# A change to a kernel

A Trainium2 kernel in Tile for eight cores. Each change is traced through the code before it is run; then its result is given, and at the end why.

## The inputs

From the reference program:

~~~python
kernel_name = 'mk_conv_seq_d1_conv_nchw256_40551f'
~~~

The reference program's inputs, by name, type and shape, before any split over the cores:

~~~text
x: bfloat16 [16, 256, 96, 96]
L0_conv_prototypes: bfloat16 [1, 16, 256]
L0_conv_pos_embed: bfloat16 [1, 256, 64, 64]
L0_conv_q_w: bfloat16 [256, 256]
L0_conv_q_b: bfloat16 [256]
L0_conv_k_w: bfloat16 [256, 256]
L0_conv_k_b: bfloat16 [256]
L0_conv_v_w: bfloat16 [256, 256]
L0_conv_v_b: bfloat16 [256]
L0_conv_out_w: bfloat16 [256, 256]
L0_conv_out_b: bfloat16 [256]
L0_conv_dw_w: bfloat16 [256, 1, 3, 3]
L0_conv_bn_g: bfloat16 [256]
L0_conv_bn_b: bfloat16 [256]
L0_conv_bn_mean: bfloat16 [256]
L0_conv_bn_var: bfloat16 [256]
L0_conv_gn_g: bfloat16 [256]
L0_conv_gn_b: bfloat16 [256]
~~~

## The kernel

This version passes the check below.

~~~python
import numpy as np
import ml_dtypes
import concourse.bass as bass
from concourse import mybir
from concourse.expressions_rust import smax, smin
from concourse.libnrt import PhysicalAddress
from concourse.replica_groups import get_dma_mask_from_physical, logical_to_physical_core_id
BF = mybir.dt.bfloat16
F32 = mybir.dt.float32
ACT = mybir.ActivationFunctionType
ALU = mybir.AluOpType
AX = mybir.AxisListType
ET = mybir.EngineType
NCORES = 8
B, C, H, W, P = 16, 256, 96, 96, 16
HW = H * W
NA = 2
SR = H // NCORES
SP_ = SR * W
NS = 4
EPS = 1e-5
SCALE = C ** -0.5
def input_shard_spec():
    return {}
def _consts():
    ident = np.eye(128, dtype=np.float32)
    s0 = np.zeros((128, 98), np.float32)
    s1 = np.zeros((128, 98), np.float32)
    for w in range(96):
        s0[w, w + 1] = 1
        s1[w, w] = 1
    u6 = np.zeros((128, 96), np.float32)
    for w in range(96):
        k, r = divmod(w, 3)
        for j, v in {0: ((2 * k - 1, 1), (2 * k, 5)), 1: ((2 * k, 3), (2 * k + 1, 3)),
                     2: ((2 * k + 1, 5), (2 * k + 2, 1))}[r]:
            u6[min(max(j, 0), 63), w] += v
    e = np.zeros((128, 2, 192), np.float32)
    mo = np.zeros((128, 2), np.float32)
    for j in range(2):
        for r in range(4):
            dy = r - j
            for p in range(P):
                if 0 <= dy <= 2:
                    e[dy * 3 + 0, j, r * 16 + p] = 1
                    e[dy * 3 + 1, j, 64 + r * 16 + p] = 1
                    e[dy * 3 + 2, j, 128 + r * 16 + p] = 1
                if dy == 1:
                    mo[64 + r * 16 + p, j] = 1
    cb = np.concatenate([ident, s0, s1, u6, e.reshape(128, 384)], axis=1).astype(ml_dtypes.bfloat16)
    blk = np.kron(np.eye(4, dtype=np.float32), np.ones((32, 32), np.float32)) / (32.0 * HW)
    cf = np.concatenate([blk, mo], axis=1).astype(np.float32)
    m = np.ones((8, 14), np.float32)
    m[0, 0] = 0
    m[7, 13] = 0
    return cb, cf, m
def kernel(tc, ins, outs):
    nc = tc.nc
    out = outs[0]
    x = ins["x"]
    I = {k[len("L0_conv_"):]: v for k, v in ins.items() if k.startswith("L0_conv_")}
    cbn, cfn, mn = _consts()
    cb_d = nc.inline_tensor(cbn, name="cst_b")
    cf_d = nc.inline_tensor(cfn, name="cst_f")
    m_d = nc.inline_tensor(mn, name="cst_m")
    from contextlib import ExitStack
    with ExitStack() as es:
        sb = es.enter_context(tc.sbuf_pool(name="sb", bufs=1))
        wk = es.enter_context(tc.sbuf_pool(name="wk", bufs=2))
        pcv = es.enter_context(tc.psum_pool(name="pcv", bufs=2))
        py = es.enter_context(tc.psum_pool(name="py", bufs=2))
        pm = es.enter_context(tc.psum_pool(name="pm", bufs=2))
        pid = nc.sync.partition_id()
        slots = [sb.tile([128, HW], BF, name=f"slot{k}") for k in range(NS)]
        xB = [sb.tile([128, 2, HW], BF, name=f"xB{j}") for j in range(2)]
        xA = [sb.tile([128, 2, 14, W], BF, name=f"xA{b}") for b in range(NA)]
        stx = [sb.tile([128, 4], F32, name=f"stx{b}") for b in range(NA)]
        rst = [sb.tile([128, 8, 4], F32, name=f"rst{b}") for b in range(NA)]
        plm = sb.tile([96, SR * 16], BF, name="plm")
        PLB = sb.tile([96, 8, SR * 16], BF, name="PLB")
        cb = sb.tile([128, cbn.shape[1]], BF, name="cb")
        cf = sb.tile([128, cfn.shape[1]], F32, name="cf")
        mA = sb.tile([96, 14], F32, name="mA")
        prot = sb.tile([16, C], BF, name="prot")
        kw = sb.tile([128, 2, C], BF, name="kw")
        qw = sb.tile([128, 2, C + 1], BF, name="qw")
        vw = sb.tile([128, 2, C], BF, name="vw")
        ow = sb.tile([128, 2, C], BF, name="ow")
        dwr = sb.tile([128, 2, 9], BF, name="dwr")
        obr = sb.tile([1, C], BF, name="obr")
        posA = sb.tile([128, 2, 10, 64], BF, name="posA")
        names = ["k_b", "v_b", "bn_g", "bn_b", "bn_mean", "bn_var", "gn_g", "gn_b"]
        vc = sb.tile([128, len(names), 2], BF, name="vc")
        ident, S0, S1, U6 = cb[:, 0:128], cb[0:96, 128:226], cb[0:96, 226:324], cb[0:64, 324:420]
        E = [cb[0:9, 420 + 192 * j:612 + 192 * j] for j in range(2)]
        blk, mo = cf[:, 0:128], [cf[:, 128 + j:129 + j] for j in range(2)]
        xr = x.rearrange("b (h p) r w -> b p h r w", p=128)
        posr = I["pos_embed"].rearrange("o (h p) i j -> (o p) h i j", p=128)
        w2 = lambda n: I[n].rearrange("(h p) e -> p h e", p=128)
        v2 = lambda n: I[n].rearrange("(h p) -> p h", p=128)
        nc.sync.dma_start(out=prot[:], in_=I["prototypes"][0])
        nc.sync.dma_start(out=kw[:], in_=w2("k_w"))
        nc.sync.dma_start(out=qw[:, :, 0:C], in_=w2("q_w"))
        nc.scalar.dma_start(out=cb[:], in_=cb_d[:, :])
        with nc.allow_non_contiguous_dma("vectors"):
            nc.gpsimd.dma_start(out=qw[:, :, C], in_=v2("q_b"))
            for i, n in enumerate(names):
                nc.gpsimd.dma_start(out=vc[:, i, :], in_=v2(n))
            nc.gpsimd.dma_start(out=obr[:], in_=I["out_b"].rearrange("(o c) -> o c", o=1))
            nc.scalar.dma_start(out=dwr[:], in_=I["dw_w"].rearrange("(h p) o a b -> p h (o a b)", p=128))
        def load_strip(b):
            top = smax(pid * SR - 1, 0)
            bot = smin(pid * SR + SR, H - 1)
            nc.sync.dma_start(out=xA[b][:, :, 1:13, :], in_=xr[b][:, :, bass.ds(pid * SR, SR), :])
            nc.sync.dma_start(out=xA[b][:, :, 0:1, :], in_=xr[b][:, :, bass.ds(top, 1), :])
            nc.sync.dma_start(out=xA[b][:, :, 13:14, :], in_=xr[b][:, :, bass.ds(bot, 1), :])
        nc.sync.dma_start(out=posA[:, :, 1:9, :], in_=posr[:, :, bass.ds(pid * 8, 8), :])
        nc.sync.dma_start(out=posA[:, :, 0:1, :], in_=posr[:, :, bass.ds(smax(pid * 8 - 1, 0), 1), :])
        nc.sync.dma_start(out=posA[:, :, 9:10, :], in_=posr[:, :, bass.ds(smin(pid * 8 + 8, 63), 1), :])
        load_strip(0)
        nc.scalar.dma_start(out=vw[:], in_=w2("v_w"))
        nc.scalar.dma_start(out=ow[:], in_=w2("out_w"))
        nc.scalar.dma_start(out=cf[:], in_=cf_d[:, :])
        nc.sync.dma_start(out=mA[:], in_=m_d[bass.ds(pid, 1), :].broadcast_to([96, 14]))
        load_strip(1)
        for j in range(2):
            for hf in range(2):
                eng = nc.gpsimd if j == 0 else nc.vector
                eng.memset(xB[j][:, hf, :].bitcast(F32), 0.0)
        for j in range(2):
            bsrc = xr.rearrange("b p h r w -> b p h (r w)")[bass.ds(smin(pid * 2 + j, B - 1), 1)]
            for q in range(4):
                cs = slice(q * 24 * W, (q + 1) * 24 * W)
                nc.sync.dma_start(out=xB[j][:, :, cs], in_=bsrc[0][:, :, cs] if False else bsrc[:, :, :, cs].rearrange("o p h f -> (o p) h f"),
                                  cond=pid > 0)
        def rsqrt(v, n, tag):
            I32 = mybir.dt.int32
            y = wk.tile([128, n], F32, name="ry" + tag)
            t = wk.tile([128, n], F32, name="rt" + tag)
            nc.vector.tensor_scalar(out=y[:].bitcast(I32), in0=v.bitcast(I32), scalar1=1, scalar2=None, op0=ALU.arith_shift_right)
            nc.vector.tensor_scalar(out=y[:].bitcast(I32), in0=y[:].bitcast(I32), scalar1=-1.0, scalar2=float(0x5F3759DF), op0=ALU.mult, op1=ALU.add)
            for _ in range(3):
                nc.vector.tensor_tensor(out=t[:], in0=y[:], in1=y[:], op=ALU.mult)
                nc.vector.scalar_tensor_tensor(out=t[:], in0=t[:], scalar=-0.5, in1=v, op0=ALU.mult, op1=ALU.mult)
                nc.vector.scalar_tensor_tensor(out=y[:], in0=t[:], scalar=1.5, in1=y[:], op0=ALU.add, op1=ALU.mult)
            return y
        ones = sb.tile([1, 128], BF, name="ones")
        nc.vector.memset(ones[:], 1.0)
        kb_bc = sb.tile([128, 2, 16], BF, name="kb_bc")
        vb_bc = sb.tile([128, 2, 128], BF, name="vb_bc")
        for h in range(2):
            nc.vector.tensor_copy(out=kb_bc[:, h, :], in_=vc[:, 0, h:h + 1].broadcast_to([128, 16]))
            nc.vector.tensor_copy(out=vb_bc[:, h, :], in_=vc[:, 1, h:h + 1].broadcast_to([128, 128]))
        protT = sb.tile([128, 2, 16], BF, name="protT")
        for h in range(2):
            t = pm.tile([128, 16], BF, name="pm")
            nc.tensor.transpose(t[:], prot[:, h * 128:(h + 1) * 128], ident[0:16, 0:16])
            nc.vector.tensor_copy(out=protT[:, h, :], in_=t[:])
        Msb = sb.tile([128, 2, C + 1], BF, name="Msb")
        for h in range(2):
            t = pm.tile([128, C + 1], F32, name="pm")
            for d in range(2):
                nc.tensor.matmul(t[:], lhsT=kw[:, d, h * 128:(h + 1) * 128], rhs=qw[:, d, :], start=d == 0, stop=d == 1)
            nc.vector.tensor_copy(out=Msb[:, h, :], in_=t[:])
        AT = sb.tile([128, 2, 16], BF, name="AT")
        a0 = sb.tile([1, 16], BF, name="a0")
        for h in range(3):
            n, cs = (128, slice(h * 128, (h + 1) * 128)) if h < 2 else (1, slice(C, C + 1))
            t = pm.tile([128, 16], F32, name="pm")
            for d in range(2):
                nc.tensor.matmul(t[0:n, :], lhsT=Msb[:, d, cs], rhs=protT[:, d, :], start=d == 0, stop=False)
            for d in range(2):
                nc.tensor.matmul(t[0:n, :], lhsT=qw[:, d, cs], rhs=kb_bc[:, d, :], start=False, stop=d == 1)
            nc.vector.tensor_scalar(out=AT[:, h, :] if h < 2 else a0[:], in0=t[0:n, :], scalar1=SCALE, scalar2=None, op0=ALU.mult)
        t = pm.tile([64, 10, 16], F32, name="pm")
        for i in range(10):
            for h in range(2):
                nc.tensor.matmul(t[:, i, :], lhsT=posA[:, h, i, :], rhs=AT[:, h, :], start=h == 0, stop=False)
            nc.tensor.matmul(t[:, i, :], lhsT=ones[:, 0:64], rhs=a0[:], start=False, stop=True)
        GA = sb.tile([64, 160], BF, name="GA")
        nc.vector.tensor_copy(out=GA[:], in_=t[:].rearrange("p i q -> p (i q)"))
        t = pm.tile([96, 160], F32, name="pm")
        nc.tensor.matmul(t[:], lhsT=U6, rhs=GA[:], start=True, stop=True)
        t6 = sb.tile([96, 5, 2, 16], F32, name="t6")
        nc.vector.tensor_scalar(out=t6[:].rearrange("p a b q -> p (a b q)"), in0=t[:], scalar1=1.0 / 36, scalar2=None, op0=ALU.mult)
        t3 = sb.tile([96, 4, 16], F32, name="t3")
        nc.vector.tensor_scalar(out=t3[:], in0=t6[:, 1:5, 0, :], scalar1=3.0, scalar2=None, op0=ALU.mult)
        PLA = sb.tile([96, 15, 16], F32, name="PLA")
        plv = PLA[:].rearrange("p (k r) q -> p k r q", r=3)
        nc.vector.scalar_tensor_tensor(out=plv[:, :, 0, :], in0=t6[:, :, 0, :], scalar=5.0, in1=t6[:, :, 1, :], op0=ALU.mult, op1=ALU.add)
        nc.vector.scalar_tensor_tensor(out=plv[:, :, 1, :], in0=t6[:, :, 1, :], scalar=5.0, in1=t6[:, :, 0, :], op0=ALU.mult, op1=ALU.add)
        nc.vector.scalar_tensor_tensor(out=plv[:, 0:4, 2, :], in0=t6[:, 0:4, 1, :], scalar=3.0, in1=t3[:], op0=ALU.mult, op1=ALU.add)
        nc.vector.tensor_copy(out=plm[:], in_=PLA[:, 1:13, :].rearrange("p r q -> p (r q)"))
        owT = sb.tile([128, 2, C], BF, name="owT")
        for d in range(2):
            t = pm.tile([128, 2, 128], BF, name="pm")
            for c in range(2):
                nc.tensor.transpose(t[:, c, :], ow[:, c, d * 128:(d + 1) * 128], ident)
            nc.scalar.copy(out=owT[:, d, :], in_=t[:].rearrange("p c q -> p (c q)"))
        M2 = sb.tile([128, 2, C], BF, name="M2")
        for h in range(2):
            t = pm.tile([128, C], F32, name="pm")
            for d in range(2):
                nc.tensor.matmul(t[:], lhsT=vw[:, d, h * 128:(h + 1) * 128], rhs=owT[:, d, :], start=d == 0, stop=d == 1)
            nc.scalar.copy(out=M2[:, h, :], in_=t[:])
        t = pm.tile([128, C], F32, name="pm")
        protR = sb.tile([128, 2, 8, 16], BF, name="protR")
        for h in range(2):
            nc.vector.tensor_copy(out=protR[:, h], in_=protT[:, h:h + 1, :].broadcast_to([128, 8, 16]))
        for d in range(2):
            nc.tensor.matmul(t[:], lhsT=protR[:, d].rearrange("p a q -> p (a q)"), rhs=M2[:, d, :], start=d == 0, stop=False)
        for d in range(2):
            nc.tensor.matmul(t[:], lhsT=vb_bc[:, d, :], rhs=owT[:, d, :], start=False, stop=False)
        nc.tensor.matmul(t[:], lhsT=ones[:], rhs=obr[:], start=False, stop=True)
        VR = sb.tile([128, C], F32, name="VR")
        nc.vector.tensor_copy(out=VR[:], in_=t[:])
        vf = sb.tile([128, len(names), 2], F32, name="vf")
        nc.vector.tensor_copy(out=vf[:], in_=vc[:])
        inv = sb.tile([128, 2], F32, name="inv")
        beta = sb.tile([128, 2], F32, name="beta")
        nc.vector.tensor_scalar(out=inv[:], in0=vf[:, 5, :], scalar1=EPS, scalar2=None, op0=ALU.add)
        nc.vector.tensor_tensor(out=inv[:], in0=rsqrt(inv[:], 2, "2")[:], in1=vf[:, 2, :], op=ALU.mult)
        nc.vector.tensor_tensor(out=beta[:], in0=inv[:], in1=vf[:, 4, :], op=ALU.mult)
        nc.vector.tensor_tensor(out=beta[:], in0=vf[:, 3, :], in1=beta[:], op=ALU.subtract)
        dws = sb.tile([128, 2, 9], BF, name="dws")
        dwT = sb.tile([9, C], BF, name="dwT")
        for h in range(2):
            nc.vector.tensor_scalar(out=dws[:, h, :], in0=dwr[:, h, :], scalar1=inv[:, h:h + 1], scalar2=None, op0=ALU.mult)
            t = pm.tile([9, 128], BF, name="pm")
            nc.tensor.transpose(t[:], dws[:, h, :], ident)
            nc.vector.tensor_copy(out=dwT[:, h * 128:(h + 1) * 128], in_=t[:])
        W1, W2, WO = [], [], []
        for j in range(2):
            w1 = sb.tile([128, C], BF, name=f"w1_{j}")
            wo2 = sb.tile([128, C], BF, name=f"w2_{j}")
            t = pm.tile([128, 2, C], F32, name="pm")
            nc.tensor.matmul(t[:, 0, :], lhsT=E[j][:, 0:128], rhs=dwT[:], start=True, stop=True)
            nc.tensor.matmul(t[0:64, 1, :], lhsT=E[j][:, 128:192], rhs=dwT[:], start=True, stop=True)
            nc.vector.tensor_tensor(out=w1[:], in0=t[:, 0, :], in1=VR[:], op=ALU.mult)
            nc.vector.tensor_tensor(out=wo2[0:64, :], in0=t[0:64, 1, :], in1=VR[0:64, :], op=ALU.mult)
            nc.vector.tensor_scalar(out=wo2[64:128, :], in0=VR[64:128, :], scalar1=mo[j][64:128, :], scalar2=None, op0=ALU.mult)
            W1.append(w1)
            W2.append(wo2)
        def softmax(xt, rows, pl, attn_out, mask=None):
            n = len(rows)
            lg = pm.tile([96, n, 16], F32, name="pm")
            for r in range(n):
                for h in range(2):
                    nc.tensor.matmul(lg[:, r, :], lhsT=rows[r][h], rhs=AT[:, h, :], start=h == 0, stop=h == 1)
            L = wk.tile([96, 24, 16], F32, name="L")
            s = wk.tile([96, 24], F32, name="s")
            nc.vector.tensor_tensor(out=L[:, 0:n], in0=lg[:], in1=pl, op=ALU.add)
            nc.vector.tensor_reduce(out=s[:, 0:n], in_=L[:, 0:n], axis=AX.X, op=ALU.max)
            nc.vector.tensor_tensor(out=L[:, 0:n], in0=L[:, 0:n], in1=s[:, 0:n].unsqueeze(2).broadcast_to([96, n, 16]), op=ALU.subtract)
            nc.scalar.activation(out=L[:, 0:n], in_=L[:, 0:n], func=ACT.Exp)
            r_ = wk.tile([96, 24], F32, name="rr")
            nc.vector.tensor_reduce(out=r_[:, 0:n], in_=L[:, 0:n], axis=AX.X, op=ALU.add)
            nc.vector.reciprocal(out=r_[:, 0:n], in_=r_[:, 0:n])
            if mask is not None:
                nc.vector.tensor_tensor(out=r_[:, 0:n], in0=r_[:, 0:n], in1=mask, op=ALU.mult)
            nc.vector.tensor_tensor(out=attn_out, in0=L[:, 0:n], in1=r_[:, 0:n].unsqueeze(2).broadcast_to([96, n, 16]), op=ALU.mult)
        def im2col(attn, im, g0, ng):
            t = pm.tile([128, ng, 98], F32, name="pm")
            for g in range(ng):
                a = attn[:, 2 * (g0 + g):2 * (g0 + g) + 4, :].rearrange("p r q -> p (r q)")
                nc.tensor.matmul(t[0:64, g, :], lhsT=a, rhs=S0, start=True, stop=True)
                nc.tensor.matmul(t[64:128, g, :], lhsT=a, rhs=S1, start=True, stop=True)
            nc.scalar.copy(out=im[:, g0:g0 + ng, :], in_=t[:])
        def conv(im, h, xv, g0, ng, sums, si):
            hs = slice(h * 128, (h + 1) * 128)
            n = ng * W
            cv = pcv.tile([128, 2, 512], F32, name="cv")
            yps = []
            for j in range(2):
                yp = py.tile([128, 512], F32, name="yp")
                yps.append(yp)
                i0 = im[:, g0:g0 + ng, 0:96]
                nc.tensor.matmul(cv[:, j, 0:n], lhsT=W1[j][:, hs], rhs=i0, start=True, stop=False)
                nc.tensor.matmul(yp[:, 0:n], lhsT=ident, rhs=xv[:, g0:g0 + ng, j, :], start=True, stop=False)
                nc.tensor.matmul(cv[:, j, 0:n], lhsT=W2[j][0:64, hs], rhs=im[0:64, g0:g0 + ng, 2:98], start=False, stop=True)
                nc.tensor.matmul(yp[:, 0:n], lhsT=W2[j][64:128, hs], rhs=im[64:128, g0:g0 + ng, 0:96], start=False, stop=True)
            g = wk.tile([128, 2, 384], BF, name="g")
            nc.scalar.activation(out=g[:, :, 0:n], in_=cv[:, :, 0:n], func=ACT.Gelu, bias=beta[:, h:h + 1])
            for j in range(2):
                nc.vector.scalar_tensor_tensor(
                    out=xv[:, g0:g0 + ng, j, :], in0=yps[j][:, 0:n].rearrange("p (g w) -> p g w", w=W), scalar=1.0,
                    in1=g[:, j, 0:n].rearrange("p (g w) -> p g w", w=W), op0=ALU.mult, op1=ALU.add,
                    accum_out=sums[:, si + j:si + j + 1])
        def affine(tot, h):
            sc = wk.tile([128, 4], F32, name="sc")
            nc.vector.tensor_copy(out=sc[:, 0:2], in_=tot)
            nc.vector.scalar_tensor_tensor(out=sc[:, 2:3], in0=sc[:, 0:1], scalar=sc[:, 0:1], in1=sc[:, 1:2], op0=ALU.mult, op1=ALU.subtract)
            nc.vector.tensor_scalar(out=sc[:, 2:3], in0=sc[:, 2:3], scalar1=-1.0, scalar2=0.0, op0=ALU.mult, op1=ALU.max)
            nc.vector.tensor_scalar(out=sc[:, 2:3], in0=sc[:, 2:3], scalar1=EPS, scalar2=None, op0=ALU.add)
            nc.vector.tensor_tensor(out=sc[:, 2:3], in0=rsqrt(sc[:, 2:3], 1, "1")[:], in1=vf[:, 6, h:h + 1], op=ALU.mult)
            nc.vector.tensor_tensor(out=sc[:, 3:4], in0=sc[:, 0:1], in1=sc[:, 2:3], op=ALU.mult)
            nc.vector.tensor_tensor(out=sc[:, 3:4], in0=vf[:, 7, h:h + 1], in1=sc[:, 3:4], op=ALU.subtract)
            return sc
        junk = sb.tile([128, 24 * W], BF, name="junk")
        yA = [xA[b][:, :, 1:13, :].rearrange("p h r w -> p h (r w)") for b in range(NA)]
        nsem = NS + 1 + 1 + NA + 7 * 2 * NA
        grp = [list(range(8))]
        with tc.collective(replica_groups=grp, shared_outs=[PLB[:], *(r[:] for r in rst), *(s[:] for s in slots)], sems=nsem) as cc:
            s_pl, s_credit = cc.sems[0], cc.sems[1]
            s_st = cc.sems[2:2 + NA]
            s_slot = cc.sems[2 + NA:2 + NA + NS]
            s_a = cc.sems[2 + NA + NS:]
            inc = cc.remote_dma_broadcast_einops(PLB[:], plm[:], remote_sem=s_pl, repeat="R p f -> S p R f")
            cc.wait_inc(s_pl, inc, acquire=[PLB[:]])
            attnA, imA, sumA = [], [], []
            for b in range(NA):
                at = sb.tile([96, 14, 16], BF, name=f"attnA{b}")
                softmax(xA[b], [[xA[b][:, h, r, :] for h in range(2)] for r in range(14)], PLA[:, 0:14, :], at[:], mask=mA[:])
                attnA.append(at)
            for b in range(NA):
                im = sb.tile([128, 6, 98], BF, name=f"imA{b}")
                im2col(attnA[b], im, 0, 3)
                im2col(attnA[b], im, 3, 3)
                sums = sb.tile([128, 8], F32, name=f"sumA{b}")
                for h in range(2):
                    xv = xA[b][:, h, 1:13, :].rearrange("p (g j) w -> p g j w", j=2)
                    for q in range(2):
                        conv(im, h, xv, 3 * q, 3, sums, h * 4 + q * 2)
                    nc.scalar.activation(out=junk[:, 0:SP_], in_=xA[b][:, h, 1:13, :].rearrange("p r w -> p (r w)"), func=ACT.Square,
                                         accum_out=stx[b][:, 2 * h + 1:2 * h + 2])
                    nc.vector.tensor_reduce(out=stx[b][:, 2 * h:2 * h + 1], in_=sums[:, 4 * h:4 * h + 4], axis=AX.X, op=ALU.add)
            def finish_strip(b):
                tot = wk.tile([128, 4], F32, name="tot")
                nc.vector.tensor_reduce(out=tot[:], in_=rst[b][:].rearrange("p r k -> p k r"), axis=AX.X, op=ALU.add)
                t = pm.tile([128, 4], F32, name="pm")
                nc.tensor.matmul(t[:], lhsT=blk, rhs=tot[:], start=True, stop=True)
                for h in range(2):
                    sc = affine(t[:, 2 * h:2 * h + 2], h)
                    nc.vector.tensor_scalar(out=yA[b][:, h, :], in0=yA[b][:, h, :],
                                            scalar1=sc[:, 2:3], scalar2=sc[:, 3:4], op0=ALU.mult, op1=ALU.add)
            outr = out.rearrange("b (h p) r w -> b h p (r w)", p=128)
            def route(arm, to):
                src = arm.pa.phys
                dst = logical_to_physical_core_id(arm.logical - arm.logical % 8 + to)
                pa = PhysicalAddress.from_phys(dst, node_id=arm.node_id_4)
                return dict(pid=pa.pnc, routing_id=pa.rid), get_dma_mask_from_physical(src % 128, dst)
            def mask_from(arm, frm):
                src = logical_to_physical_core_id(arm.logical - arm.logical % 8 + frm)
                return get_dma_mask_from_physical(src, arm.pa.phys % 128)
            def arm_strip(arm, b):
                rank = arm.logical % 8
                if rank:
                    to, m = route(arm, 0)
                    for h in range(2):
                        cc.remote_dma(slots[(2 * b + h) % NS][:, rank * SP_:(rank + 1) * SP_], yA[b][:, h, :],
                                      remote_sem=s_a[(b * 2 + h) * 7 + rank - 1], dma_engine_mask=m, **to)
                else:
                    for r in range(8):
                        for h in range(2):
                            k = (2 * b + h) % NS
                            cs = slice(r * SP_, (r + 1) * SP_)
                            if r == 0:
                                src = yA[b][:, h, :]
                            else:
                                src = slots[k][:, cs]
                                cc.wait_inc(s_a[(b * 2 + h) * 7 + r - 1], mask_from(arm, r).bit_count(), acquire=[src])
                            nc.sync.dma_start(out=outr[b, h][:, cs], in_=src)
            units = [(j, h, s) for j in range(2) for h in range(2) for s in range(1, 8)]
            def arm_units(arm, us):
                rank = arm.logical % 8
                if rank:
                    to, m = route(arm, 0)
                    for u in us:
                        j, h, s = units[u]
                        if s != rank:
                            continue
                        cc.wait_inc(s_credit, 1, block_collective=True)
                        cc.remote_dma(slots[u % NS][:], xB[j][:, h, :], remote_sem=s_slot[u % NS], dma_engine_mask=m, **to)
                else:
                    for u in us:
                        j, h, s = units[u]
                        to, m = route(arm, s)
                        cc.remote_sem_update(s_credit, dma_engine_mask=m & -m, release=[slots[u % NS][:]], **to)
                        cc.wait_inc(s_slot[u % NS], mask_from(arm, s).bit_count(), acquire=[slots[u % NS][:]])
                        nc.sync.dma_start(out=outr[NA + 2 * (s - 1) + j, h], in_=slots[u % NS][:])
            def stats_send(b):
                inc = cc.remote_dma_broadcast_einops(rst[b][:], stx[b][:], remote_sem=s_st[b], repeat="R p f -> S p R f")
                cc.wait_inc(s_st[b], inc, acquire=[rst[b][:]])
            stats_send(0)
            finish_strip(0)
            for arm in tc.SwitchCoreId([ET.Pool, ET.SP]):
                arm_strip(arm, 0)
            stats_send(1)
            finish_strip(1)
            for j in range(2):
                at = sb.tile([96, 98, 16], BF, name="attnB")
                nc.vector.memset(at[:, 0:1, :], 0.0)
                nc.vector.memset(at[:, 97:98, :], 0.0)
                im = sb.tile([128, 48, 98], BF, name="imB")
                pl = PLB[:].rearrange("p a (r q) -> p (a r) q", q=16)
                for q in range(4):
                    rows = [[xB[j][:, h, r * W:(r + 1) * W] for h in range(2)] for r in range(24 * q, 24 * q + 24)]
                    softmax(xB[j], rows, pl[:, 24 * q:24 * q + 24, :], at[:, 1 + 24 * q:25 + 24 * q, :])
                for g in range(12):
                    im2col(at, im, 4 * g, 4)
                for h in range(2):
                    sums = wk.tile([128, 24], F32, name="sums")
                    sq = wk.tile([128, 4], F32, name="sq")
                    st2 = wk.tile([128, 2], F32, name="st2")
                    xv = xB[j][:, h, :].rearrange("p (g j w) -> p g j w", j=2, w=W)
                    for q in range(4):
                        for g in range(3):
                            conv(im, h, xv, 4 * (3 * q + g), 4, sums, 2 * (3 * q + g))
                        nc.scalar.activation(out=junk[:], in_=xB[j][:, h, q * 24 * W:(q + 1) * 24 * W], func=ACT.Square,
                                             accum_out=sq[:, q:q + 1])
                    nc.vector.tensor_reduce(out=st2[:, 0:1], in_=sums[:], axis=AX.X, op=ALU.add)
                    nc.vector.tensor_reduce(out=st2[:, 1:2], in_=sq[:], axis=AX.X, op=ALU.add)
                    t = pm.tile([128, 2], F32, name="pm")
                    nc.tensor.matmul(t[:], lhsT=blk, rhs=st2[:], start=True, stop=True)
                    sc = affine(t[:], h)
                    nc.vector.tensor_scalar(out=xB[j][:, h, :], in0=xB[j][:, h, :], scalar1=sc[:, 2:3], scalar2=sc[:, 3:4],
                                            op0=ALU.mult, op1=ALU.add)
            for arm in tc.SwitchCoreId([ET.Pool, ET.SP]):
                arm_strip(arm, 1)
                arm_units(arm, range(28))
~~~

## The check

Each version is built for the chip and then run in the instruction-level simulator with its race detector on. The run must end, and the outputs must be finite and agree with the reference within bounds. A version can fail by a data race, a semaphore race, a deadlock, NaN or inf, wrong values, a read of memory that it has not written, or a refusal by the build. The simulator fills memory that was never written with NaN and refuses most reads of bytes that still belong to an earlier tile. Tile gives a tile its slot at its first write; tiles of one tag take their slots in the order in which the code first writes them, while other ready work may be reordered; a deadlock over slots is found when the kernel is built.

## Change 1, to the kernel above

~~~diff
--- before.py
+++ after.py
@@ -17,7 +17,8 @@
 NA = 2
 SR = H // NCORES
 SP_ = SR * W
-NS = 4
+NS = 8
+UQ = HW // 2
 EPS = 1e-5
 SCALE = C ** -0.5
 def input_shard_spec():
@@ -35,7 +36,7 @@
         for j, v in {0: ((2 * k - 1, 1), (2 * k, 5)), 1: ((2 * k, 3), (2 * k + 1, 3)),
                      2: ((2 * k + 1, 5), (2 * k + 2, 1))}[r]:
             u6[min(max(j, 0), 63), w] += v
-    e = np.zeros((128, 2, 192), np.float32)
+    e = np.zeros((128, 2, 256), np.float32)
     mo = np.zeros((128, 2), np.float32)
     for j in range(2):
         for r in range(4):
@@ -47,7 +48,7 @@
                     e[dy * 3 + 2, j, 128 + r * 16 + p] = 1
                 if dy == 1:
                     mo[64 + r * 16 + p, j] = 1
-    cb = np.concatenate([ident, s0, s1, u6, e.reshape(128, 384)], axis=1).astype(ml_dtypes.bfloat16)
+    cb = np.concatenate([ident, s0, s1, u6, e.reshape(128, 512)], axis=1).astype(ml_dtypes.bfloat16)
     blk = np.kron(np.eye(4, dtype=np.float32), np.ones((32, 32), np.float32)) / (32.0 * HW)
     cf = np.concatenate([blk, mo], axis=1).astype(np.float32)
     m = np.ones((8, 14), np.float32)
@@ -71,7 +72,7 @@
         py = es.enter_context(tc.psum_pool(name="py", bufs=2))
         pm = es.enter_context(tc.psum_pool(name="pm", bufs=2))
         pid = nc.sync.partition_id()
-        slots = [sb.tile([128, HW], BF, name=f"slot{k}") for k in range(NS)]
+        slots = [sb.tile([128, UQ], BF, name=f"slot{k}") for k in range(NS)]
         xB = [sb.tile([128, 2, HW], BF, name=f"xB{j}") for j in range(2)]
         xA = [sb.tile([128, 2, 14, W], BF, name=f"xA{b}") for b in range(NA)]
         stx = [sb.tile([128, 4], F32, name=f"stx{b}") for b in range(NA)]
@@ -92,7 +93,7 @@
         names = ["k_b", "v_b", "bn_g", "bn_b", "bn_mean", "bn_var", "gn_g", "gn_b"]
         vc = sb.tile([128, len(names), 2], BF, name="vc")
         ident, S0, S1, U6 = cb[:, 0:128], cb[0:96, 128:226], cb[0:96, 226:324], cb[0:64, 324:420]
-        E = [cb[0:9, 420 + 192 * j:612 + 192 * j] for j in range(2)]
+        E = [cb[0:9, 420 + 256 * j:676 + 256 * j] for j in range(2)]
         blk, mo = cf[:, 0:128], [cf[:, 128 + j:129 + j] for j in range(2)]
         xr = x.rearrange("b (h p) r w -> b p h r w", p=128)
         posr = I["pos_embed"].rearrange("o (h p) i j -> (o p) h i j", p=128)
@@ -114,25 +115,28 @@
             nc.sync.dma_start(out=xA[b][:, :, 1:13, :], in_=xr[b][:, :, bass.ds(pid * SR, SR), :])
             nc.sync.dma_start(out=xA[b][:, :, 0:1, :], in_=xr[b][:, :, bass.ds(top, 1), :])
             nc.sync.dma_start(out=xA[b][:, :, 13:14, :], in_=xr[b][:, :, bass.ds(bot, 1), :])
+        load_strip(0)
         nc.sync.dma_start(out=posA[:, :, 1:9, :], in_=posr[:, :, bass.ds(pid * 8, 8), :])
         nc.sync.dma_start(out=posA[:, :, 0:1, :], in_=posr[:, :, bass.ds(smax(pid * 8 - 1, 0), 1), :])
         nc.sync.dma_start(out=posA[:, :, 9:10, :], in_=posr[:, :, bass.ds(smin(pid * 8 + 8, 63), 1), :])
-        load_strip(0)
         nc.scalar.dma_start(out=vw[:], in_=w2("v_w"))
         nc.scalar.dma_start(out=ow[:], in_=w2("out_w"))
         nc.scalar.dma_start(out=cf[:], in_=cf_d[:, :])
         nc.sync.dma_start(out=mA[:], in_=m_d[bass.ds(pid, 1), :].broadcast_to([96, 14]))
         load_strip(1)
+        zc = sb.tile([128, 1], F32, name="zc")
+        mhalf = sb.tile([128, 2], F32, name="mhalf")
+        nc.vector.memset(mhalf[:], -0.5)
+        nc.vector.memset(zc[:], 0.0)
+        nc.gpsimd.memset(xB[1][:, 0, :].bitcast(F32), 0.0)
+        nc.scalar.copy(out=xB[1][:, 1, :].bitcast(F32), in_=zc[:].broadcast_to([128, HW // 2]))
         for j in range(2):
-            for hf in range(2):
-                eng = nc.gpsimd if j == 0 else nc.vector
-                eng.memset(xB[j][:, hf, :].bitcast(F32), 0.0)
-        for j in range(2):
-            bsrc = xr.rearrange("b p h r w -> b p h (r w)")[bass.ds(smin(pid * 2 + j, B - 1), 1)]
+            bid = pid + NA if j == 0 else smin(pid + (NA + 7), B - 1)
+            bsrc = xr.rearrange("b p h r w -> b p h (r w)")[bass.ds(bid, 1)]
+            kw_ = {} if j == 0 else dict(cond=pid > 0)
             for q in range(4):
                 cs = slice(q * 24 * W, (q + 1) * 24 * W)
-                nc.sync.dma_start(out=xB[j][:, :, cs], in_=bsrc[0][:, :, cs] if False else bsrc[:, :, :, cs].rearrange("o p h f -> (o p) h f"),
-                                  cond=pid > 0)
+                nc.sync.dma_start(out=xB[j][:, :, cs], in_=bsrc[:, :, :, cs].rearrange("o p h f -> (o p) h f"), **kw_)
         def rsqrt(v, n, tag):
             I32 = mybir.dt.int32
             y = wk.tile([128, n], F32, name="ry" + tag)
@@ -232,15 +236,17 @@
         W1, W2, WO = [], [], []
         for j in range(2):
             w1 = sb.tile([128, C], BF, name=f"w1_{j}")
-            wo2 = sb.tile([128, C], BF, name=f"w2_{j}")
+            w2_ = sb.tile([128, C], BF, name=f"w2_{j}")
+            wo = sb.tile([128, C], BF, name=f"wo_{j}")
             t = pm.tile([128, 2, C], F32, name="pm")
             nc.tensor.matmul(t[:, 0, :], lhsT=E[j][:, 0:128], rhs=dwT[:], start=True, stop=True)
-            nc.tensor.matmul(t[0:64, 1, :], lhsT=E[j][:, 128:192], rhs=dwT[:], start=True, stop=True)
+            nc.tensor.matmul(t[:, 1, :], lhsT=E[j][:, 128:256], rhs=dwT[:], start=True, stop=True)
             nc.vector.tensor_tensor(out=w1[:], in0=t[:, 0, :], in1=VR[:], op=ALU.mult)
-            nc.vector.tensor_tensor(out=wo2[0:64, :], in0=t[0:64, 1, :], in1=VR[0:64, :], op=ALU.mult)
-            nc.vector.tensor_scalar(out=wo2[64:128, :], in0=VR[64:128, :], scalar1=mo[j][64:128, :], scalar2=None, op0=ALU.mult)
+            nc.vector.tensor_tensor(out=w2_[:], in0=t[:, 1, :], in1=VR[:], op=ALU.mult)
+            nc.scalar.activation(out=wo[:], in_=VR[:], func=ACT.Copy, scale=mo[j])
             W1.append(w1)
-            W2.append(wo2)
+            W2.append(w2_)
+            WO.append(wo)
         def softmax(xt, rows, pl, attn_out, mask=None):
             n = len(rows)
             lg = pm.tile([96, n, 16], F32, name="pm")
@@ -277,8 +283,8 @@
                 i0 = im[:, g0:g0 + ng, 0:96]
                 nc.tensor.matmul(cv[:, j, 0:n], lhsT=W1[j][:, hs], rhs=i0, start=True, stop=False)
                 nc.tensor.matmul(yp[:, 0:n], lhsT=ident, rhs=xv[:, g0:g0 + ng, j, :], start=True, stop=False)
-                nc.tensor.matmul(cv[:, j, 0:n], lhsT=W2[j][0:64, hs], rhs=im[0:64, g0:g0 + ng, 2:98], start=False, stop=True)
-                nc.tensor.matmul(yp[:, 0:n], lhsT=W2[j][64:128, hs], rhs=im[64:128, g0:g0 + ng, 0:96], start=False, stop=True)
+                nc.tensor.matmul(cv[:, j, 0:n], lhsT=W2[j][:, hs], rhs=im[:, g0:g0 + ng, 2:98], start=False, stop=True)
+                nc.tensor.matmul(yp[:, 0:n], lhsT=WO[j][:, hs], rhs=i0, start=False, stop=True)
             g = wk.tile([128, 2, 384], BF, name="g")
             nc.scalar.activation(out=g[:, :, 0:n], in_=cv[:, :, 0:n], func=ACT.Gelu, bias=beta[:, h:h + 1])
             for j in range(2):
@@ -286,15 +292,21 @@
                     out=xv[:, g0:g0 + ng, j, :], in0=yps[j][:, 0:n].rearrange("p (g w) -> p g w", w=W), scalar=1.0,
                     in1=g[:, j, 0:n].rearrange("p (g w) -> p g w", w=W), op0=ALU.mult, op1=ALU.add,
                     accum_out=sums[:, si + j:si + j + 1])
-        def affine(tot, h):
-            sc = wk.tile([128, 4], F32, name="sc")
-            nc.vector.tensor_copy(out=sc[:, 0:2], in_=tot)
-            nc.vector.scalar_tensor_tensor(out=sc[:, 2:3], in0=sc[:, 0:1], scalar=sc[:, 0:1], in1=sc[:, 1:2], op0=ALU.mult, op1=ALU.subtract)
-            nc.vector.tensor_scalar(out=sc[:, 2:3], in0=sc[:, 2:3], scalar1=-1.0, scalar2=0.0, op0=ALU.mult, op1=ALU.max)
-            nc.vector.tensor_scalar(out=sc[:, 2:3], in0=sc[:, 2:3], scalar1=EPS, scalar2=None, op0=ALU.add)
-            nc.vector.tensor_tensor(out=sc[:, 2:3], in0=rsqrt(sc[:, 2:3], 1, "1")[:], in1=vf[:, 6, h:h + 1], op=ALU.mult)
-            nc.vector.tensor_tensor(out=sc[:, 3:4], in0=sc[:, 0:1], in1=sc[:, 2:3], op=ALU.mult)
-            nc.vector.tensor_tensor(out=sc[:, 3:4], in0=vf[:, 7, h:h + 1], in1=sc[:, 3:4], op=ALU.subtract)
+        def affine(mean, msq, hs, n, pool_pow):
+            sc = wk.tile([128, 4, 2], F32, name="sc")
+            m, v, a, b_ = (sc[:, k, 0:n] for k in range(4))
+            nc.vector.tensor_copy(out=m, in_=mean)
+            nc.vector.tensor_tensor(out=v, in0=m, in1=m, op=ALU.mult)
+            nc.vector.tensor_tensor(out=v, in0=msq, in1=v, op=ALU.subtract)
+            nc.vector.tensor_scalar(out=v, in0=v, scalar1=0.0, scalar2=EPS, op0=ALU.max, op1=ALU.add)
+            if pool_pow:
+                nc.gpsimd.tensor_tensor(out=a, in0=v, in1=mhalf[:, 0:n], op=ALU.pow)
+                r = a
+            else:
+                r = rsqrt(v, n, str(n))[:]
+            nc.vector.tensor_tensor(out=a, in0=r, in1=vf[:, 6, hs], op=ALU.mult)
+            nc.vector.tensor_tensor(out=b_, in0=m, in1=a, op=ALU.mult)
+            nc.vector.tensor_tensor(out=b_, in0=vf[:, 7, hs], in1=b_, op=ALU.subtract)
             return sc
         junk = sb.tile([128, 24 * W], BF, name="junk")
         yA = [xA[b][:, :, 1:13, :].rearrange("p h r w -> p h (r w)") for b in range(NA)]
@@ -329,10 +341,11 @@
                 nc.vector.tensor_reduce(out=tot[:], in_=rst[b][:].rearrange("p r k -> p k r"), axis=AX.X, op=ALU.add)
                 t = pm.tile([128, 4], F32, name="pm")
                 nc.tensor.matmul(t[:], lhsT=blk, rhs=tot[:], start=True, stop=True)
+                tv = t[:].rearrange("p (h k) -> p h k", k=2)
+                sc = affine(tv[:, :, 0], tv[:, :, 1], slice(0, 2), 2, True)
                 for h in range(2):
-                    sc = affine(t[:, 2 * h:2 * h + 2], h)
                     nc.vector.tensor_scalar(out=yA[b][:, h, :], in0=yA[b][:, h, :],
-                                            scalar1=sc[:, 2:3], scalar2=sc[:, 3:4], op0=ALU.mult, op1=ALU.add)
+                                            scalar1=sc[:, 2, h:h + 1], scalar2=sc[:, 3, h:h + 1], op0=ALU.mult, op1=ALU.add)
             outr = out.rearrange("b (h p) r w -> b h p (r w)", p=128)
             def route(arm, to):
                 src = arm.pa.phys
@@ -342,42 +355,48 @@
             def mask_from(arm, frm):
                 src = logical_to_physical_core_id(arm.logical - arm.logical % 8 + frm)
                 return get_dma_mask_from_physical(src, arm.pa.phys % 128)
+            def landing(b, h, r):
+                return slots[(2 * b + h) * 2 + r // 4][:, (r % 4) * SP_:(r % 4 + 1) * SP_]
             def arm_strip(arm, b):
                 rank = arm.logical % 8
                 if rank:
                     to, m = route(arm, 0)
                     for h in range(2):
-                        cc.remote_dma(slots[(2 * b + h) % NS][:, rank * SP_:(rank + 1) * SP_], yA[b][:, h, :],
+                        cc.remote_dma(landing(b, h, rank), yA[b][:, h, :],
                                       remote_sem=s_a[(b * 2 + h) * 7 + rank - 1], dma_engine_mask=m, **to)
                 else:
-                    for r in range(8):
-                        for h in range(2):
-                            k = (2 * b + h) % NS
-                            cs = slice(r * SP_, (r + 1) * SP_)
+                    for h in range(2):
+                        for r in range(8):
                             if r == 0:
                                 src = yA[b][:, h, :]
                             else:
-                                src = slots[k][:, cs]
+                                src = landing(b, h, r)
                                 cc.wait_inc(s_a[(b * 2 + h) * 7 + r - 1], mask_from(arm, r).bit_count(), acquire=[src])
-                            nc.sync.dma_start(out=outr[b, h][:, cs], in_=src)
-            units = [(j, h, s) for j in range(2) for h in range(2) for s in range(1, 8)]
-            def arm_units(arm, us):
+                            nc.sync.dma_start(out=outr[b, h][:, r * SP_:(r + 1) * SP_], in_=src)
+            units = [(0, h, s, q) for h in range(2) for s in (0, 1, 4, 2, 6, 3, 5, 7) for q in range(2)]
+            units += [(1, h, s, q) for h in range(2) for s in (1, 4, 2, 6, 3, 5) for q in range(2)]
+            remote = [u for u in units if u[2]]
+            def arm_units(arm):
                 rank = arm.logical % 8
                 if rank:
                     to, m = route(arm, 0)
-                    for u in us:
-                        j, h, s = units[u]
+                    for v, (j, h, s, q) in enumerate(remote):
                         if s != rank:
                             continue
                         cc.wait_inc(s_credit, 1, block_collective=True)
-                        cc.remote_dma(slots[u % NS][:], xB[j][:, h, :], remote_sem=s_slot[u % NS], dma_engine_mask=m, **to)
+                        cc.remote_dma(slots[v % NS][:], xB[j][:, h, q * UQ:(q + 1) * UQ], remote_sem=s_slot[v % NS], dma_engine_mask=m, **to)
                 else:
-                    for u in us:
-                        j, h, s = units[u]
-                        to, m = route(arm, s)
-                        cc.remote_sem_update(s_credit, dma_engine_mask=m & -m, release=[slots[u % NS][:]], **to)
-                        cc.wait_inc(s_slot[u % NS], mask_from(arm, s).bit_count(), acquire=[slots[u % NS][:]])
-                        nc.sync.dma_start(out=outr[NA + 2 * (s - 1) + j, h], in_=slots[u % NS][:])
+                    v = 0
+                    for j, h, s, q in units:
+                        src = xB[j][:, h, q * UQ:(q + 1) * UQ]
+                        if s:
+                            to, m = route(arm, s)
+                            src = slots[v % NS][:]
+                            cc.remote_sem_update(s_credit, dma_engine_mask=m & -m, release=[src], **to)
+                            cc.wait_inc(s_slot[v % NS], mask_from(arm, s).bit_count(), acquire=[src])
+                            v += 1
+                        bid = s + (NA if j == 0 else NA + 7)
+                        nc.sync.dma_start(out=outr[bid, h][:, q * UQ:(q + 1) * UQ], in_=src)
             def stats_send(b):
                 inc = cc.remote_dma_broadcast_einops(rst[b][:], stx[b][:], remote_sem=s_st[b], repeat="R p f -> S p R f")
                 cc.wait_inc(s_st[b], inc, acquire=[rst[b][:]])
@@ -412,9 +431,11 @@
                     nc.vector.tensor_reduce(out=st2[:, 1:2], in_=sq[:], axis=AX.X, op=ALU.add)
                     t = pm.tile([128, 2], F32, name="pm")
                     nc.tensor.matmul(t[:], lhsT=blk, rhs=st2[:], start=True, stop=True)
-                    sc = affine(t[:], h)
-                    nc.vector.tensor_scalar(out=xB[j][:, h, :], in0=xB[j][:, h, :], scalar1=sc[:, 2:3], scalar2=sc[:, 3:4],
-                                            op0=ALU.mult, op1=ALU.add)
+                    sc = affine(t[:, 0:1], t[:, 1:2], slice(h, h + 1), 1, False)
+                    for q in range(2):
+                        cs = slice(q * UQ, (q + 1) * UQ)
+                        nc.vector.tensor_scalar(out=xB[j][:, h, cs], in0=xB[j][:, h, cs], scalar1=sc[:, 2, 0:1], scalar2=sc[:, 3, 0:1],
+                                                op0=ALU.mult, op1=ALU.add)
             for arm in tc.SwitchCoreId([ET.Pool, ET.SP]):
                 arm_strip(arm, 1)
-                arm_units(arm, range(28))
+                arm_units(arm)
~~~

### Trace

1. Hunks in order.
   - `NS` goes 4 to 8, and `UQ = HW // 2` is 4608.
   - `e`, `cb` and `E` widen from 192 to 256 columns per `j`.
   - Slots become `[128, UQ]`.
   - `load_strip(0)` moves above the `posA` loads.
   - `zc` and `mhalf` are new. The zero fill covers `xB[1]` only, and the image map of `xB` changes.
   - `W2` is split into `w2_` and `wo`, and `conv` contracts over 128 rows.
   - `affine` is rewritten with a GpSimd pow, and `finish_strip` calls it once for both halves.
   - `landing`, `arm_strip`, `units` and `arm_units` are rewritten around half planes.
   - The final scaling of `xB` is split in two.

2. Space, because the pool is nearly full. Slots: 8 x 9216 = 73728 bytes, as 4 x 18432 was. Padded to 32 bytes:
   - slots, `xB` and `xA`: 73728 + 73728 + 10752 = 158208.
   - `stx`, `rst`, `plm`, `PLB`: 3776, giving 161984.
   - `cb` 1888, `cf` 544, `mA` 64, `prot` 512, `kw` 1024, `qw` 1056, `vw` and `ow` 2048, `dwr` 64, `obr` 512, `posA` 2560, `vc` 32: giving 172288.
   - `zc` and `mhalf` 64, then `ones` through `PLA` 4224: giving 176576.
   - `owT`, `M2`, `protR`, `VR`, `vf`, `inv`, `beta`, `dws`, `dwT`: 4288, giving 180864.
   - Six weight tiles 3072, `junk` 4608, `attnA` 896, `imA` 2368, `sumA` 64, `attnB` 3136, `imB` 9408: giving 204416.
   - `wk`: `L` 1536, `g` 1536, `s`, `rr` and `sums` 288, and eight small tiles 256, so 3616 x 2 = 7232.

   The total is 211648. The Trainium skill's SBUF page gives 224 KiB minus a 16 KiB descriptor scratch, which is about 208 KiB. It fits with about 1,200 bytes left, provided the builder reserves nothing else.

3. Constant columns. Before `e` come 128 + 98 + 98 + 96 = 420 columns. With `j = 1`, `E` ends at 676 + 256 = 932, which is the width of `cb`. Columns 192 to 255 of each `e` are zero.

4. New weights. Is `t[64:128, 1, :]` written? `lhsT=E[j][:, 128:256]` has 128 columns, so all 128 partitions are. Its second `start=True` clears bits in the bank of `t[:, 0, :]`, but that group is already complete and the skill's PSUM page says only bits are cleared, not data. Rows 64 to 127 of `w2_` are 0 x `VR` = 0. `wo` is `VR` scaled per partition by `mo[j]`, a `[128, 1]` F32 operand read by ScalarE, which accepts a pointer scale. Rows 0 to 63 of `mo` are zero.

5. Full contraction in `conv`. Could a zero weight meet NaN in `im`? `im2col` writes `t[0:64, g, :]` and `t[64:128, g, :]` over all 98 columns and copies both halves, so every row is finite. Row block 64 to 127 at offset 0:96 is the centre tap, where `wo` needs it. The sums equal the old ones.

6. Filling `xB`. For `j = 0`, `bid = pid + 2` gives 2, 5 and 9 on cores 0, 3 and 7, loaded with no condition, so the lost memsets of `xB[0]` leave no gap: four loads of 24 rows cover 96. For `j = 1`, `smin(pid + 9, 15)` gives 10 on core 1, 15 on core 6 and 15 on core 7. Core 0 skips the load and keeps zeros: half 0 from GpSimd, half 1 from the ScalarE copy of `zc`, 4608 F32 elements, after the memset of `zc`. No byte stays unwritten.

7. `affine`. In `finish_strip`, `tv` splits column `2h + k`. `stx` puts the sum at `2h` and the squares at `2h + 1`, so `tv[:, :, 0]` is the mean. `msq` is the only PSUM input of its instruction. GpSimd sees `v`, `mhalf` and `a`, all in SBUF. Whether pow is a legal GpSimd operation the Trainium skill does not say; no printed rule refuses it. `mhalf` is filled with -0.5 early. `a` is rewritten in place by gain, and the callers read `sc[:, 2, ...]` and `sc[:, 3, ...]`. In the other branch `rsqrt(v, 1, "1")` takes `sc[:, 1, 0:1]`, four-byte aligned. `max` 0 then `add` EPS keeps the zero image on core 0 finite.

8. Strip landing. For `b = 0, h = 0, r = 1` it is slot 0, columns 1152 to 2304. For `b = 0, h = 1, r = 4`, slot 3, columns 0 to 1152. For `b = 1, h = 1, r = 7`, slot 7, columns 3456 to 4608. Index `(2b + h) * 2 + r // 4` never repeats across strips, so strip 1 overwrites nothing of strip 0. Semaphores: 8 + 2 + 2 + 28 = 40, and `s_a` starts at 12 with 28 left, last index 27.

9. Units. `units` holds 32 entries for `j = 0` and 24 for `j = 1`; `remote` drops four with `s = 0`, leaving 52. Core 0 counts `v` only under `if s:`, so both sides number alike. First trips: the two `s = 0` units copy from its own `xB[0]` to image 2; then `v = 0` and `v = 1` are core 1, slots 0 and 1. Middle: `v = 28` is `(1, 0, 1, 0)`, slot 4, image 10. Last: `v = 51` is `(1, 1, 5, 1)`, slot 3, image 14. Images 2 to 9 and 10 to 15 are each written once. Core 7 has no `j = 1` unit and waits for no credit there.

10. Slot reuse. Unit `v = 8` reuses slot 0; its credit carries `release=[src]`, so it follows the read of unit 0, which follows `wait_inc(s_slot[0], ...)`. Strip reads of slots 0 to 7 are covered by the same releases on the first eight units. No circular wait appears: each sender's order is a subsequence of core 0's.

11. Credits. Units 0 and 1 both credit core 1, and eight slots let the second credit be ready before unit 0 returns, whereas the old gap of 7 exceeded four slots. Can credit 1 satisfy the wait meant for credit 0? In written order, `wait_inc(s_slot[0], ...)` stands between them. If that wait does not hold back the credit queue, both credits leave in order through the same one engine, `m & -m`. The skill's DMA page says a semaphore increment is a strongly ordered write landing after every earlier write from that SDMA engine, so credit 0 lands first. How the builder places these updates, and how the detector models them, is not printed, so this stays the one open risk.

12. Weighing. Shapes, writers, space and unit numbering all close. The riskiest new access is the back-to-back pair on `s_credit`, closed by `dma_engine_mask=m & -m` together with the intervening slot wait; space at about 1,200 bytes and pow on GpSimd come next. The forecast is a pass, with a semaphore race as the likeliest alternative.

Verdict before the run: it passes the check (chance of passing: 68 in 100).

### Result

The version failed with a semaphore race.

~~~text
concourse.bass_interp.WorkerRaceCondition: Worker process crashed during simulation: 5 (exit code 1)
Worker 5 raised bass_rust.SemaphoreRace: Pool (I-37223) waits for semaphore $102 collective_1_88 >= 1, which can be met by core 0 (I-5131) (incremented it to 1) and also by core 0 (I-5134) (incremented it to 2): on hardware the wait may pass after either.
~~~

## Trying a fix

On core 4, Pool waits for a count of 1 on `$102`, most likely `s_credit`. Core 0's I-5131 raises it to 1 and I-5134 to 2, likely the credits for `(0, 0, 4, 0)` and `(0, 0, 4, 1)`. The `for q in range(2)` in `units` makes them neighbours in `remote`, numbers 2 and 3. Step 11's defence fails: `wait_inc(s_slot[...])` holds only the store, and two writes through one engine are not ordered. Credit v on Pool follows arrivals up to v - 8 only, so it needs same-core credits eight units apart. Seven senders in rotation give seven. One credit per pair, releasing both slots, supplies the order: pairs recur after 7 or 6 pairs, and arrivals are known from four pairs back. Every sender's pairs are mended.

~~~diff
--- before.py
+++ after.py
@@ -384,5 +384,6 @@
                         if s != rank:
                             continue
-                        cc.wait_inc(s_credit, 1, block_collective=True)
+                        if q == 0:
+                            cc.wait_inc(s_credit, 1, block_collective=True)
                         cc.remote_dma(slots[v % NS][:], xB[j][:, h, q * UQ:(q + 1) * UQ], remote_sem=s_slot[v % NS], dma_engine_mask=m, **to)
                 else:
@@ -393,5 +394,6 @@
                             to, m = route(arm, s)
                             src = slots[v % NS][:]
-                            cc.remote_sem_update(s_credit, dma_engine_mask=m & -m, release=[src], **to)
+                            if q == 0:
+                                cc.remote_sem_update(s_credit, dma_engine_mask=m & -m, release=[src, slots[(v + 1) % NS][:]], **to)
                             cc.wait_inc(s_slot[v % NS], mask_from(arm, s).bit_count(), acquire=[src])
                             v += 1
~~~

Both sides skip the second credit, so the 52 units use 26 credits. At `q == 0` the number `v` is even, so the pair takes slots `v % NS` and the next one, never past 7. A sender's next credit follows its previous pair's arrival, hence its previous wait. No space or semaphore is added. The remaining risks are how `release=` treats two buffers and a value fault hidden by the race; both look small, so a pass is likely. Chance of passing: 87 in 100.

The patched version passed the check.

The run confirms that one credit per pair removes the unordered increment; the patched version was not run on a chip. This cures the fault, since the next credit follows the earlier arrival. The first half now waits until both slots are free, giving up that overlap. "two writes through one engine are not ordered" says what the check takes for these two credits; of the chip it is too broad, since the Trainium skill's DMA page calls semaphore increments strongly ordered. No other printed place needs mending.

## Why change 1 failed

The deciding rule is that of a counted wait: an increment it did not count must be ordered after the wait or after the counted increments.

The passing kernel shared `s_credit` too, but its units for one core lay at least 7 apart over 4 slots. Credit u+7 releases the slot of u+3, whose store follows the store of u on the SP queue, and that store needs u's arrival.

The objection is the checker's, and the printed code shows no harm to data from this pair: both credits leave on one engine (`m & -m`), the DMA page calls semaphore increments strongly ordered, and a wait passing at 2 is merely late. The check does not take the second credit as ordered after the first on their one engine, so it reports the second credit.

The trace in hindsight. Step 11 found the pair but defended it wrongly: "In written order, `wait_inc(s_slot[0], ...)` stands between them." The call's `acquire=[src]` names the slot of unit v, whereas the next credit's `release` names another slot; of the two sides, only the receiver of the credit passes `block_collective=True`.

Its fallback, in-order credits, answers whether the chip is harmed. It appeals to the rule's second alternative, an order after the counted increment, but the check does not take that order from a shared engine, and nothing orders the second increment after the first wait. Step 11 had already seen that the old gap of 7 exceeded four slots, while the new gap is 1 against eight. Following `release` back to v-7 would have shown the missing order. Step 12 repeated the mistake when it called the pair closed by the mask "together with the intervening slot wait".

Step 10's slot reuse and step 9's numbering hold. The patched version keeps the pow and the tight space of step 12 and passed, so neither was a fault in that run.

To carry over. When a change makes units of one receiver consecutive or adds slots, follow each credit's `release` back to see whether it comes after the receiver's previous wait on that semaphore, or after the increments which that wait counts by an order that the check accepts. A non-blocking `cc.wait_inc` between two signals does not by itself hold back the second signal when that signal's `release` names another buffer.
